# A change to a kernel

A Trainium2 kernel in raw Bass. Each change is traced through the code before it is run; then its result is given, and at the end why.

## The inputs

From the reference program:

~~~python
kernel_name = 'mk_seq_preln_d1_jaxref_r4_b75da5'
~~~

The reference program's inputs, by name, type and shape:

~~~text
L0_attn_x: float32 [4, 2048, 256]
L0_attn_Wq: float32 [256, 256]
L0_attn_bq: float32 [256]
L0_attn_Wk: float32 [256, 256]
L0_attn_bk: float32 [256]
L0_attn_Wv: float32 [256, 256]
L0_attn_bv: float32 [256]
L0_attn_Wo: float32 [256, 256]
L0_attn_bo: float32 [256]
L0_attn_prior_lambda: float32 []
L0_ffn_wqkv: float32 [2, 256, 1536]
L0_ffn_q_scale: float32 [2, 64]
L0_ffn_k_scale: float32 [2, 64]
L0_ffn_wo: float32 [2, 512, 256]
L0_ffn_ln_g: float32 [2, 256]
L0_ffn_ln_b: float32 [2, 256]
L0_ffn_w1: float32 [2, 256, 1364]
L0_ffn_b1: float32 [2, 1364]
L0_ffn_w2: float32 [2, 682, 256]
L0_ffn_b2: float32 [2, 256]
~~~

## The kernel

This version passes the check below. Parts that the changes do not touch are left out, as marked.

~~~python
from contextlib import ExitStack
import numpy as np
import concourse.bass as bass
from concourse import mybir
F32 = mybir.dt.float32
BF16 = mybir.dt.bfloat16
F32R = mybir.dt.float32r
ALU = mybir.AluOpType
ACT = mybir.ActivationFunctionType
X = mybir.AxisListType.X
NB, L, D = 4, 2048, 256
W = L // 128
NT = NB * W
EPS = 1e-5
LOWEST = -3.4028234663852886e38
HA, DA = 16, 16
# ... lines 17 to 19 left out
QPART = [0, 1, 2, 0, 1, 0]
KPART = [0, 0, 0, 1, 1, 2]
class Queue:
    def __init__(self, eng):
        self.eng, self.seen = eng, {}
    def wait_ge(self, sem, value):
        if self.seen.get(sem, 0) < value:
            self.eng.wait_ge(sem, value)
            self.seen[sem] = value
class Count:
    def __init__(self, sem):
        self.sem, self.n = sem, 0
    def on(self, inst, by=1):
        inst.then_inc(self.sem, by)
        self.n += by
        return self.n
class Phase:
    def __init__(self, nc, tag):
        self.nc, self.tag, self.ctx, self.held = nc, tag, ExitStack(), []
    def sem(self, name):
        self.held.append(self.nc.alloc_semaphore(f"{self.tag}_{name}"))
        return self.held[-1]
# ... lines 42 to 45 left out
    def sems(self, name, n):
        return [self.sem(f"{name}{i}") for i in range(n)]
# ... lines 48 to 61 left out
    one = prior()[0]
    g = np.zeros(d.shape, np.float32)
    near = np.abs(d) <= BAND
    g[near] = one[d[near] + BAND]
    return g
def windows(r0):
    a, e = max(r0 - BAND, 0), min(r0 - BAND + WIN, L)
    while a < e:
# ... lines 70 to 76 stand in the diff
    out = [(0, "v", j) for j in range(4)]
    for b in range(NB):
        if b:
# ... lines 80 to 86 stand in the diff
def first_units(j):
    return [("turned", 0, j, half) for half in range(2)] + [("project", 0, 0, j, n) for n in "qk"]
EARLY_VALUES = [("values", 0, j, half) for j in range(2) for half in range(2)]
def unit_steps():
    units = {}
    def plan(n, *what):
        while n in units:
            n += 1
        units[n] = what
# ... lines 96 to 98 left out
    for k, what in enumerate(("project", 0, 1, j, n) for j in range(4) for n in "qk"):
# ... lines 100 to 119 left out
def halves_of(n):
    return (1, 0) if n % W < W // 2 else (0, 1)
class Slots:
    def __init__(self):
        self.bank, self.n, self.held, self.turn = {}, [0] * 7, set(), 0
    def take(self, key, n_banks, hold=False):
        self.turn += 1
        while self.turn % n_banks in self.held:
            self.turn += 1
        i = self.turn % n_banks
        self.n[i] += 1
        self.bank[key] = (i, self.n[i])
        if hold:
# ... lines 133 to 138 stand in the diff
    ver, hT_end, n_hT = {}, {}, 0
    count = {k: {} for k in ("normed", "proj", "rstd")}
    def tick(kind, key):
        count[kind][key] = len(count[kind]) + 1
    def unit(what, n_banks):
        nonlocal n_hT
        if what[0] == "stats":
            tick("rstd", what)
            return
# ... lines 148 to 156 stand in the diff
        if what[0] == "project":
            tick("proj", what)
        if what[0] == "out_project":
            tick("rstd", what)
    for j in range(4):
        tick("rstd", ("stats", 0, j))
        for what in first_units(j):
            t.take(what, 7)
            tick("normed" if what[0] == "turned" else "proj", what)
# ... lines 166 to 203 stand in the diff
def attention(nc, xs, x1, a):
    ph = Phase(nc, "a")
    sb = ph.sb
    at = xs[:, (NB - 1) * W:NB * W, :]
    parts = {n: nc.dram_tensor(n + "_parts", [NB, 2, 3, 128, L], BF16, kind="Internal").ap() for n in "qk"}
    stage = [sb(f"stage{i}", [128, 3, 512], BF16) for i in range(4)]
    less, less_k = sb("less", [128, 512]), sb("less_k", [128, 512])
    qp = [sb(f"qp{i}", [128, L], BF16) for i in range(3)]
    kp = [sb(f"kp{i}", [128, L], BF16) for i in range(3)]
# ... lines 213 to 215 left out
    xc = [sb(f"xc{i}", [128, 4, D]) for i in range(2)]
    hT = [sb(f"hT{i}", [128, 2, 512]) for i in range(2)]
    wt = {n: sb("w" + n, [128, 2, D]) for n in "qkvo"}
    bias = {n: sb("b" + n, [128, 2]) for n in "qkv"}
    bo, bv_wide = sb("bo", [128, D]), sb("bv_wide", [128, 2, 128])
    ident = sb("ident", [128, 128])
    identb = sb("identb", [128, 128], BF16)
    gt = sb("gt", [96, WIN])
    gp = [sb(f"gp{i}", [96, WIN], BF16) for i in range(3)]
# ... lines 225 to 230 stand in the diff
    junk = sb("junk", [128, 512], BF16)
    sel = sb("sel", [96, 32], BF16)
    self32 = sb("self32", [96, 32])
    lam, lam4 = sb("lam", [128, 1]), sb("lam4", [128, 1])
    nh = sb("nh", [128, 4])
    st = sb("st", [128, 4, 6])
    mv, mv2 = sb("mv", [128, W, 2]), sb("mv2", [128, 4, 2])
    rs, rs2 = sb("rs", [128, W]), sb("rs2", [128, 4])
    ve = sb("ve", [128, 4])
    mx = [sb(f"mx{i}", [128, W, 4]) for i in range(2)]
    nm, r1 = sb("nm", [128, W]), sb("r1", [128, W])
    pk = sb("pk", [128, 3, W], BF16)
    row = sb("row", [48, 128], BF16)
    rc = sb("rc", [128, 4, 4])
    bank = [ph.ps(f"b{i}", [128, 512]) for i in range(3)]
    wide = [ph.ps(f"w{i}", [128, 1024]) for i in range(2)]
    po = ph.ps("po", [128, 512])
    banks = [x[:, :] for x in bank] + [wide[i][:, c:c + 512] for i in range(2) for c in (0, 512)]
    units = unit_steps()
    slot, before_main, ver, hT_end, count = attention_tables(units)
    chunks = load_chunks()
    where = {c: k for k, c in enumerate(chunks)}
# ... lines 253 to 258 stand in the diff
    s_whole, s_less, s_mid, s_lo = ph.sem("proj_whole"), ph.sem("proj_less"), ph.sem("proj_mid"), ph.sem("proj_lo")
    s_kless, s_kmid, s_klo = ph.sem("first_k_less"), ph.sem("first_k_mid"), ph.sem("first_k_lo")
    s_part = ph.sems("parts_stored", 4)
    s_ve, s_rstd, s_norm = ph.sem("ve"), ph.sem("rstd"), ph.sem("normed")
# ... lines 263 to 272 stand in the diff
    def split_done(m):
        if m <= FIRST and m % 2 == 0:
            return s_klo, m // 2
# ... lines 276 to 282 stand in the diff
            i, k = slot[key]
            if k > 1:
                pe.wait_ge(s_free[i], k - 1)
            if i > 2 and k == before_main[i] + 1:
                pe.wait_ge(s_exp[(i - 3) // 2], NS)
            return banks[i], s_full[i]
        def turned(what):
            _, b, j, half = what
            bk, full = claim(what)
            pe.wait_ge(s_ident, 16)
            pe.wait_ge(s_norm, count["normed"][what])
# ... lines 294 to 298 left out
        def hT_in(what, half_key):
            i, k = slot[half_key]
            pe.wait_ge(s_free[i], k)
            return hT[ver[what] % 2] if what in ver else hT0[half_key[2]]
        def project(what):
            _, b, c, j, n = what
            bk, full = claim(what)
            src = hT_in(what, ("turned", b, j, 1))
# ... lines 307 to 312 left out
        def values(what):
            _, b, j, half = what
            bk, full = claim(what)
            src = hT_in(what, ("turned", b, j, 1))
            pe.wait_ge(s_const, CONST)
# ... lines 318 to 324 left out
        def out_T(what):
            _, b, w0 = what
            bk, full = claim(what)
            i, k = slot["out", b * HA + HA - 1]
            pe.wait_ge(s_free[i], k)
            for i in range(2):
                for c in range(2):
                    m = eng.transpose(bk[:, c * 256 + i * 128:c * 256 + i * 128 + 128], at[:, w0 + i, c * 128:c * 128 + 128], ident[:, :])
            m.then_inc(full, 1)
        def out_project(what):
            _, b, w0 = what
            bk, full = claim(what)
            src = hT_in(what, ("out_T", b, w0))
# ... lines 338 to 345 left out
        def pass1(n, c):
            g, qb = divmod(n + LEAD, W)
            if g < NB * HA:
                s = g % 3
                bk, full = claim(("p1", g, qb, c))
                pe.wait_ge(s_pack[s], PACK * (g // 3 + 1))
# ... lines 352 to 355 left out
        def pass2(n, u):
            g, kb = divmod(n, W)
# ... lines 358 to 360 left out
            pe.wait_ge(s_row[s], 48 * (g // 3 + 1))
            if n:
                pe.wait_ge(s_exp[u], n)
            else:
                pe.wait_ge(s_free[3 + 2 * u], before_main[3 + 2 * u])
                pe.wait_ge(s_free[4 + 2 * u], before_main[4 + 2 * u])
                pe.wait_ge(s_setup, 3)
            banded = [w for q in range(4) for w in windows(kb * 128 + 32 * q) if w[0] // 2 == u]
            for c in range(2):
                for r in range(4):
                    o = kb * 128 + 32 * r
                    m = eng.matmul(wide[u][32 * r:32 * r + 32, c * 512:c * 512 + 512], kp[s][0:99, o:o + 32],
# ... lines 373 to 391 stand in the diff
            g, kb = divmod(n, W)
            b, h = divmod(g, HA)
            i, k = slot["values", b, 3, 1]
            pe.wait_ge(s_free[i], k)
            for u in halves_of(n):
                pe.wait_ge(s_exp[u], n + 1)
# ... lines 398 to 402 left out
            m.then_inc(s_pv, 1)
        def rows_T(what):
            bk, full = claim(what)
            pe.wait_ge(s_setup, 1)
            pe.wait_ge(s_pk, what[1] + 1)
            for o, n in ((0, 32), (32, 16)):
                m = eng.transpose(bk.bitcast(BF16)[o:o + n, 0:128], pk[:, :, :].rearrange("p a b -> p (a b)")[:, o:o + n], identb[:, :])
            m.then_inc(full, 1)
        def finish_T(what):
            bk, full = claim(what)
            pe.wait_ge(s_osb, what[1] + 1)
            for s in range(4):
                m = eng.transpose(bk[:, s * 128:s * 128 + 128], osb[:, s * 128:s * 128 + 128], ident[:, :])
            m.then_inc(full, 1)
# ... lines 417 to 419 left out
        for what in EARLY_VALUES:
            values(what)
        bk, full = claim("bias")
        pe.wait_ge(s_bvw, 1)
        pe.wait_ge(s_wo, 32)
        for c in range(2):
            m = eng.matmul(bk[:, 0:D], bv_wide[:, c, :], wt["o"][:, c, :], start=c == 0, stop=c == 1)
        m.then_inc(full, 1)
        pe.wait_ge(s_ones, 1)
        pe.wait_ge(s_nh, 2)
# ... lines 430 to 450 stand in the diff
        def hT_free(what):
            if ver.get(what, 0) > 2:
                i, k = slot[hT_end[ver[what] - 2]]
                act.wait_ge(s_full[i], k)
        def turned(what):
            half = what[3]
            i, k = slot[what]
            hT_free(what)
            act.wait_ge(s_full[i], k)
            h = hT[ver[what] % 2] if what in ver else hT0[what[2]]
            eng.activation(h[:, :, half * 256:half * 256 + 256], banks[i].rearrange("p (c n) -> p c n", c=2), ACT.Copy).then_inc(s_free[i], 1)
        def values(what):
            _, b, j, half = what
            i, k = slot[what]
            if b > 1:
                act.wait_ge(s_pv, S * (b - 1))
            act.wait_ge(s_full[i], k)
            w = 4 * j + 2 * half
            eng.activation(v[b % 2][:, w:w + 2, :, 0:DA], banks[i].rearrange("p (w h d) -> p w h d", w=2, d=DA), ACT.Copy).then_inc(s_free[i], 1)
        def out_T(what):
            o = (what[2] % 4) * 128
            i, k = slot[what]
            hT_free(what)
            act.wait_ge(s_full[i], k)
            eng.activation(hT[ver[what] % 2][:, :, o:o + 256], banks[i].rearrange("p (c n) -> p c n", c=2), ACT.Copy).then_inc(s_free[i], 1)
        def project(what):
            _, b, c, j, n = what
            i, k = slot[what]
            m = count["proj"][what]
            act.wait_ge(s_full[i], k)
            if m > 4:
                act.wait_ge(*split_done(m - 4))
                act.wait_ge(*stored(m - 4))
            eng.activation(tmp[(m - 1) % 4][:, :], banks[i], ACT.Identity, bias=bias[n][:, c:c + 1]).then_inc(s_whole, 1)
            eng.activation(stage[(m - 1) % 4][:, 0, :], banks[i], ACT.Identity, bias=bias[n][:, c:c + 1]).then_inc(s_free[i], 1)
        def pass2(n, u):
            if 0 <= n < NS:
                act.wait_ge(s_wide[u], n + 1)
# ... lines 489 to 494 stand in the diff
            for what in first_units(j):
                work[what[0]](what)
        for what in EARLY_VALUES:
            values(what)
        for n in range(-LEAD, NS + 1):
            for u in halves_of(n):
# ... lines 501 to 506 stand in the diff
                if g:
                    i, k = slot["out", g - 1]
                    act.wait_ge(s_full[i], k)
                eng.activation(osb[:, :], po[:, :], ACT.Copy).then_inc(s_osb, 1)
        for w0 in range(0, W, 2):
            out_T(("out_T", NB - 1, w0))
    def vector(eng):
        dve = Queue(eng)
        step = Count(s_dve)
        n_ve, junk_of = [0], []
        def variance(src):
            dve.wait_ge(s_rstd, n_ve[0])
            n_ve[0] += 1
            eng.tensor_scalar(ve[:, 0:src.shape[1]], src, EPS, None, ALU.add).then_inc(s_ve, 1)
        def stats(what):
            _, b, j = what
            src = xc_of((b, "v", j))
            dve.wait_ge(*x_in((b, "v", j)))
            if b > 1:
                dve.wait_ge(s_norm, count["normed"]["turned", b - 1, j, 1])
            for i in range(4):
                t = eng.bn_stats(st[:, i, :], src[:, i, :])
            dve.wait_ge(s_dve, step.on(t))
            for i in range(4):
                t = eng.bn_aggr(mv[:, 4 * j + i, :], st[:, i, :])
            dve.wait_ge(s_dve, step.on(t))
            variance(mv[:, 4 * j:4 * j + 4, 1])
        def normal(what):
            _, b, j, half = what
            x = xc_of((b, "v", j))
            dve.wait_ge(s_rstd, count["rstd"]["stats", b, j])
            dve.wait_ge(*x_in((b, "v", j)))
            for i in (2 * half, 2 * half + 1):
                w = 4 * j + i
                t = eng.tensor_scalar(x[:, i, :], x[:, i, :], mv[:, w, 0:1], rs[:, w:w + 1], ALU.subtract, ALU.mult)
            t.then_inc(s_norm, 1)
        def split_k(what):
            m = count["proj"][what]
            i, k = slot[what]
            z = stage[(m - 1) % 4]
            dve.wait_ge(s_whole, m)
            dve.wait_ge(s_free[i], k)
            if m > 2:
                dve.wait_ge(s_klo, m // 2 - 1)
            eng.tensor_tensor(less_k[:, :], tmp[(m - 1) % 4][:, :], z[:, 0, :], ALU.subtract).then_inc(s_kless, 1)
            dve.wait_ge(s_kless, m // 2)
# ... lines 553 to 558 stand in the diff
            i0 = w0 % 4
            x = xc_of(chunk(what))
            x2 = x[:, i0:i0 + 2, :]
            dve.wait_ge(s_xb, 4 * b + w0 // 4 + 1)
            dve.wait_ge(s_full[i], k)
            eng.tensor_tensor(x2, banks[i].rearrange("p (w d) -> p w d", d=D), x2, ALU.add).then_inc(s_free[i], 1)
            dve.wait_ge(s_free[i], k)
            for w in range(2):
                t = eng.bn_stats(st[:, w, :], x[:, i0 + w, :])
            dve.wait_ge(s_dve, step.on(t))
            if 8 * b + w0 // 2 > 1:
                dve.wait_ge(s_xs, 8 * b + w0 // 2 - 1)
            for w in range(2):
                t = eng.bn_aggr(mv2[:, i0 + w, :], st[:, w, :])
            dve.wait_ge(s_dve, step.on(t))
            variance(mv2[:, i0:i0 + 2, 1])
        def pass1(n, c):
            g, qb = divmod(n + LEAD, W)
# ... lines 577 to 579 left out
            dve.wait_ge(s_full[i], k)
            o = 512 * c - 128 * qb
            if -512 - BAND < o < 128 + BAND:
                if junk_of:
                    dve.wait_ge(*junk_of.pop())
                junk_of.append((s_free[i], k))
                t = eng.tensor_tensor_reduce(junk[:, :], banks[i], gw[:, o + WIDE0:o + WIDE0 + 512], 1.0, LOWEST, ALU.add, ALU.max, mx[g % 2][:, qb, c:c + 1])
            else:
                t = eng.tensor_reduce(mx[g % 2][:, qb, c:c + 1], banks[i], X, ALU.max)
# ... lines 589 to 609 stand in the diff
            i, k = slot[what]
            z = banks[i].rearrange("p (s j e) -> p s j e", s=4, j=4)
            dve.wait_ge(s_full[i], k)
            if g:
                i2, k2 = slot["out", g - 1]
                dve.wait_ge(s_free[i2], k2)
            t = step.on(eng.reciprocal(rc[:, :, :], z[:, :, :, DA]))
            if b and h == 0:
                i2, k2 = slot["out_T", b - 1, W - 2]
                dve.wait_ge(s_full[i2], k2)
# ... lines 620 to 638 stand in the diff
        eng.tensor_copy(identb[:, :], ident[:, :])
# ... lines 640 to 646 stand in the diff
        dve.wait_ge(s_dve, step.on(eng.tensor_copy(gp[1][:, :], g1)))
        dve.wait_ge(s_dve, step.on(eng.tensor_tensor(g2, g1, gp[1][:, :], ALU.subtract)))
        dve.wait_ge(s_dve, step.on(eng.tensor_copy(gp[2][:, :], g2)))
        for i in range(3):
            t = eng.tensor_copy(mt[32 * i:32 * i + 32, :], gp[i][32 * i:32 * i + 32, :])
        t.then_inc(s_setup, 1)
        i, k = slot["bias"]
        dve.wait_ge(s_full[i], k)
        dve.wait_ge(s_wo, 32)
        eng.tensor_tensor(bo[:, :], banks[i][:, 0:D], bo[:, :], ALU.add).then_inc(s_free[i], 1)
        dve.wait_ge(s_free[i], k)
        dve.wait_ge(s_setup, 3)
        after = None
        for n in range(-LEAD, NS + 1):
            pass1(n, 0)
            pass1(n, 1)
            if after:
                out_project(after)
                after = None
            pass1(n, 2)
            if n in units:
                if units[n][0] == "stats":
                    stats(units[n])
# ... lines 670 to 682 stand in the diff
        def rstd(dst, n):
            n_ve[0] += 1
            pool.wait_ge(s_ve, n_ve[0])
            eng.tensor_tensor(dst, ve[:, 0:n], nh[:, 0:n], ALU.pow).then_inc(s_rstd, 1)
        def project_lo(what):
            m = count["proj"][what]
# ... lines 689 to 692 left out
            pool.wait_ge(s_free[i], k)
            if n > 1:
                pool.wait_ge(s_lo, n - 1)
            eng.tensor_tensor(less[:, :], tmp[(m - 1) % 4][:, :], z[:, 0, :], ALU.subtract).then_inc(s_less, 1)
# ... lines 697 to 699 left out
            eng.tensor_tensor(z[:, 2, :], less[:, :], z[:, 1, :], ALU.subtract).then_inc(s_lo, 1)
        def normal(what):
            _, b, j, half = what
            x = xc_of((b, "v", j))
            pool.wait_ge(s_rstd, count["rstd"]["stats", b, j])
            pool.wait_ge(*x_in((b, "v", j)))
            for i in (2 * half, 2 * half + 1):
# ... lines 707 to 712 stand in the diff
            pool.wait_ge(s_free[i], k)
            pool.wait_ge(*x_in(key))
            x = xc_of(key)
            eng.tensor_tensor(x[:, :, :], x[:, :, :], bo[:, :].unsqueeze(1).to_broadcast([128, 4, D]), ALU.add).then_inc(s_xb, 1)
        def second(what):
            _, b, w0 = what
            i0 = w0 % 4
            rstd(rs2[:, i0:i0 + 2], 2)
            pool.wait_ge(s_rstd, count["rstd"][what])
            for w in range(2):
                t = eng.tensor_scalar(xs[:, b * W + w0 + w, :], xc_of(chunk(what))[:, i0 + w, :], mv2[:, i0 + w, 0:1], rs2[:, i0 + w:i0 + w + 1],
                                      ALU.subtract, ALU.mult)
            t.then_inc(s_xs, 1)
        eng.memset(nh[:, :], -0.5).then_inc(s_nh, 1)
        for i in range(2):
            t = eng.memset(v[i][:, :, :, DA:DA + 1], 1.0)
        t.then_inc(s_nh, 1)
# ... lines 730 to 741 stand in the diff
                if after[0] == "out_project":
                    second(after)
                after = None
            if n + 1 in units:
                if units[n + 1][0] == "turned":
                    normal(units[n + 1])
                if units[n + 1][0] == "out_T" and units[n + 1][2] % 4 == 0:
                    biased(units[n + 1][1], units[n + 1][2] // 4)
            if n in units:
                if units[n][0] == "stats":
# ... lines 752 to 761 stand in the diff
            if k < len(chunks):
                b, _, j = chunks[k]
                eng.dma_start(xc[k % 2][:, :, :], a["x"][b, j * 512:j * 512 + 512, :].rearrange("(w p) d -> p w d", p=128)).then_inc(s_x[k % 2], 16)
        def turned(what):
            _, b, j, half = what
            if half == 1:
                i, k = slot[what]
                if where[b, "v", j] + 2 < len(chunks):
                    sp.wait_ge(s_full[i], k)
                load(where[b, "v", j] + 2)
        def project(what):
            _, b, c, j, n = what
            m = count["proj"][what]
            sp.wait_ge(*split_done(m))
            eng.dma_start(parts[n][b, c, :, :, j * 512:j * 512 + 512].rearrange("t p n -> p t n"), stage[(m - 1) % 4][:, :, :]).then_inc(s_part[(m - 1) % 4], 16)
        def pack(g):
            b, h = divmod(g, HA)
            s, r0 = g % 3, 16 * (h % 8)
            m = count["proj"]["project", b, h // 8, 3, "k"]
            for k in range(m - 3, m + 1):
# ... lines 782 to 790 stand in the diff
            i, k = slot[what]
            sp.wait_ge(s_free[i], k)
            if g > 2:
                sp.wait_ge(s_wide[1], (g - 2) * W)
            for p in range(3):
                eng.dma_start(qp[s][96 + p:97 + p, :], row[16 * p:16 * p + 16, :]).then_inc(s_row[s], 16)
# ... lines 797 to 810 stand in the diff
                    sp.wait_ge(s_x1[k % 2], 16 * n_st)
                    sp.wait_ge(s_xs, b * 8 + w0 // 2 + 1)
                load(k + 2)
        def load_w(n, sem):
            eng.dma_start(wt[n][:, :, :], a["w" + n].rearrange("(c p) n -> p c n", p=128)).then_inc(sem, 16)
        load(0)
# ... lines 817 to 823 left out
        eng.dma_start(gw[:, :], a["wide"]).then_inc(s_const, 16)
        eng.dma_start(gt[:, :], a["prior"]).then_inc(s_const, 16)
        eng.dma_start(self32[:, :], a["sel"]).then_inc(s_const, 16)
# ... lines 827 to 829 left out
        for j in range(4):
            turned(("turned", 0, j, 1))
            for n in "qk":
                project(("project", 0, 0, j, n))
        pack(0)
        pack(1)
        after = norm = None
# ... lines 837 to 842 stand in the diff
            if after:
                if after[0] == "project":
                    project(after)
                else:
                    store(after)
                    norm = after
                after = None
            if n in units:
# ... lines 851 to 858 stand in the diff
            norm = ("out_project", NB - 1, w0)
# ... lines 860 to 865 stand in the diff
        block.scalar(scalar)
        block.vector(vector)
        block.gpsimd(gpsimd)
        block.sync(sync)
    ph.close()
HL, DL = 8, 64
NEG = -3.3895313892515355e38
FC, TAIL = 5, 42
ROUNDS = [(0, 112), (112, 15)]
PASSES = ((0, 0), (0, 1), (1, 0))
def rotary():
    half = np.arange(0, DL, 2, dtype=np.float32)
# ... lines 878 to 895 left out
def shift_in(eng, xs, dst, sem, g):
    t = 4 * g
    up = xs[:, t:t + 4, 128:256]
    for p, n in ROUNDS:
        eng.dma_start(dst[p + 1:p + 1 + n, :, :], up[p:p + n, :, :]).then_inc(sem, 16)
    o = int(t % W == 0)
    eng.dma_start(dst[0:1, o:4, :], xs[127:128, t - 1 + o:t + 3, 128:256]).then_inc(sem, 16)
def local_layer(nc, xs, layer, a):
    ph = Phase(nc, f"l{layer}")
# ... lines 905 to 924 left out
    nm, sm, rc = ([sb(f"{n}{i}", [128, HL]) for i in range(2)] for n in ("nm", "sm", "rc"))
# ... lines 926 to 929 left out
    S = [ph.ps(f"S{i}", [128, 512]) for i in range(2)]
# ... lines 931 to 935 left out
    s_ident, s_cq, s_cw = ph.sem("ident"), ph.sems("cq", 2), ph.sem("cw")
    s_sh, s_z, s_tab = ph.sems("sh", 2), ph.sem("zero_row"), ph.sems("tab", 3)
    s_wqh, s_wql, s_woh, s_wol = ph.sem("wq_hi"), ph.sem("wq_lo"), ph.sem("wo_hi"), ph.sem("wo_lo")
    s_mask, s_kT0, s_idb, s_nh = ph.sem("mask"), ph.sem("kT_zero"), ph.sem("identb"), ph.sem("nh")
    s_xT, s_qkv, s_qkT, s_sim, s_pT, s_pv, s_out = (ph.sem(n) for n in ("xT", "qkv", "qkT", "sim", "pT", "pv", "out"))
    s_xh, s_xl, s_qk, s_v, s_sq = (ph.sem(n) for n in ("x_hi", "x_lo", "qk", "v", "squares"))
    s_qh, s_ql, s_kh, s_kl = (ph.sem(n) for n in ("q_hi", "q_lo", "k_hi", "k_lo"))
    s_qs, s_ks = ph.sems("q_stacked", 2), ph.sems("k_stacked", 3)
    s_max, s_exp, s_rc, s_norm, s_half = (ph.sem(n) for n in ("max", "exp", "recip", "normed", "out_half"))
# ... lines 945 to 953 left out
    def tensor(eng):
        pe = Queue(eng)
        def x_T(t):
            g = t // 4
            src = [xs[:, t, 0:128], sh[g % 2][:, t % 4, :]]
# ... lines 959 to 990 left out
        def sim(t, pair):
# ... lines 992 to 1002 left out
            step = slots[-1] - slots[0] or 1
# ... lines 1004 to 1042 left out
        def on(f, t, *args):
            if 0 <= t < NT:
                f(t, *args)
# ... lines 1046 to 1064 left out
    def scalar(eng):
# ... lines 1066 to 1097 left out
        def sim(t, pair):
# ... lines 1099 to 1103 left out
            for h in range(2):
                hh = 2 * pair + h
                dst = p[t % 2][:, hh, :, :].rearrange("p k n -> p (k n)") if w else p[t % 2][:, hh, 1, :]
                src = s[:, h * 256:h * 256 + 256] if w else z[:, h, 1, :]
# ... lines 1108 to 1120 left out
        def on(f, t, *args):
            if 0 <= t < NT:
                f(t, *args)
# ... lines 1124 to 1217 left out
        def on(f, t, *args):
            if 0 <= t < NT:
                f(t, *args)
# ... lines 1221 to 1280 left out
        def on(f, t, *args):
            if 0 <= t < NT:
                f(t, *args)
# ... lines 1284 to 1294 left out
    def sync(eng):
        sp = Queue(eng)
# ... lines 1297 to 1302 left out
        def stack(t, n):
# ... lines 1304 to 1306 left out
            for h in range(2):
                rows = slice(64 * h, 64 * h + 64)
# ... lines 1309 to 1345 left out
def feed_forward(nc, xs, layer, last, x1, y, s_y, a):
    ph = Phase(nc, f"f{layer}")
# ... lines 1348 to 1351 left out
    r1, r2 = sb("r1", [128, 2, (2 * FC + 1) * 128]), sb("r2", [128, FC + 1, D])
# ... lines 1353 to 1359 left out
    mv, ve, rs = ([sb(f"{n}{i}", [128, 4, w]) for i in range(2)] for n, w in (("mv", 2), ("ve", 1), ("rs", 1)))
# ... lines 1361 to 1372 left out
    s_ident, s_c1, s_cw, s_nh = ph.sem("ident"), ph.sem("c1"), ph.sem("cw"), ph.sem("nh")
    s_w1h, s_w1l, s_w2h, s_w2l = ph.sem("w1_hi"), ph.sem("w1_lo"), ph.sem("w2_hi"), ph.sem("w2_lo")
    s_bias, s_b1 = ph.sem("bias"), ph.sem("b1")
    s_st, s_ve, s_rs, s_norm, s_T, s_hh, s_hl = (ph.sem(n) for n in ("stats", "var", "rstd", "normed", "turned", "h_hi", "h_lo"))
# ... lines 1377 to 1383 left out
    def tensor(eng):
        pe = Queue(eng)
        def turned(g, i):
# ... lines 1387 to 1480 left out
    def vector(eng):
# ... lines 1482 to 1495 left out
        def normal(g, i):
            s, t = g % 2, 4 * g + i
            dve.wait_ge(s_rs, g + 1)
            if g:
                dve.wait_ge(s_T, t - 3)
            for c, src in enumerate((xs[:, t, 0:128], sh[g % 3][:, i, :])):
                n = eng.tensor_scalar(hn[i][:, c * 128:c * 128 + 128], src, mv[s][:, i, 0:1], rs[s][:, i, :], ALU.subtract, ALU.mult)
            n.then_inc(s_norm, 1)
# ... lines 1504 to 1561 left out
    def gpsimd(eng):
# ... lines 1563 to 1568 left out
        def rstd(g):
            s = g % 2
            pool.wait_ge(s_ve, g + 1)
            eng.tensor_tensor(rs[s][:, :, 0], ve[s][:, :, 0], nh[:, :], ALU.pow).then_inc(s_rs, 1)
# ... lines 1573 to 1595 left out
    def sync(eng):
        sp = Queue(eng)
# ... lines 1598 to 1632 left out
def program(nc, a, y):
    x1 = nc.dram_tensor("x1", [NB, L, D], F32, kind="Internal").ap()
    with nc.sbuf_tensor("xs", [128, NT, D], F32) as xs, nc.semaphore("stored") as s_y:
# ... lines 1636 to 1639 left out
def kernel(**inputs):
# ... lines 1641 to 1646 left out
    rows = lambda x: np.concatenate([x[..., :FC * 128], tail(x[..., FC * 128:]), tail(x[..., FC * 128:])], -1)
    two = lambda x: np.stack(np.split(x, 2, -1), -1)
# ... lines 1649 to 1667 left out
~~~

## The check

Each version is built for the chip and then run in the instruction-level simulator with its race detector on. The run must end, and the outputs must be finite and agree with the reference within bounds. A version can fail by a data race, a semaphore race, a deadlock, NaN or inf, wrong values, a read of memory that it has not written, or a refusal by the build. The simulator fills memory that was never written with NaN and refuses most reads of bytes that still belong to an earlier tile.

## Change 1, to the kernel above

~~~diff
--- before.py
+++ after.py
@@ -70,7 +70,7 @@
         z = min(e, (a // 512 + 1) * 512)
         yield a // 512, a % 512, a - (r0 - BAND), z - a
         a = z
-LEAD = W + 3
+LEAD = W + 4
 S = HA * W
 NS = NB * S
 def load_chunks():
@@ -80,7 +80,8 @@
             out += [(b - 1, "o", j) for j in range(4)]
         if b + 1 < NB:
             out += [(b + 1, "v", j) for j in range(4)]
-    return out + [(NB - 1, "o", j) for j in range(4)]
+    return out + [(NB - 1, "o", j) for j in range(2)]
+LATE = [(NB - 1, "o", j) for j in range(2, 4)]
 def chunk_units(b, j):
     return ([("turned", b, j, half) for half in range(2)] + [("values", b, j, half) for half in range(2)]
             + [("project", b, c, j, n) for c in range(2) for n in "qk"])
@@ -133,6 +134,10 @@
             self.held.add(i)
     def drop(self, key):
         self.held.discard(self.bank[key][0])
+def rows_at(n):
+    return (n + LEAD) // W if (n + LEAD) % W == 1 and W < n + LEAD <= NS + 1 else 0
+def out_at(n):
+    return n // W if n % W == 1 and n > 1 else 0
 HOLDS = ("project", "values", "out_project")
 def attention_tables(units):
     t = Slots()
@@ -148,9 +153,9 @@
         if (what[0] == "turned" and what[3] == 0) or (what[0] == "out_T" and what[2] % 4 == 0):
             n_hT += 1
         if n_hT:
-            ver[what] = n_hT
+            ver[what] = ver[("out_T",) + what[1:]] if what[0] == "out_project" else n_hT
             if what[0] in HOLDS:
-                hT_end[n_hT] = what
+                hT_end[ver[what]] = what
         t.take(what, n_banks, what[0] in HOLDS)
     def rest(what):
         t.drop(what)
@@ -166,38 +171,38 @@
     for what in EARLY_VALUES:
         t.take(what, 7)
     t.take("bias", 7)
-    before_main = list(t.n)
-    after, todo, later = None, [], []
+    after = None
     for n in range(-LEAD, NS + 1):
-        todo, later = later, []
+        if n == 0:
+            before_main = list(t.n)
+        ring = 7 if n < 0 else 3
         g1, qb = divmod(n + LEAD, W)
         p1 = n + LEAD < NS
         for c in range(2):
             if p1:
-                t.take(("p1", g1, qb, c), 3)
+                t.take(("p1", g1, qb, c), ring)
         if after:
             rest(after)
             after = None
         if n + 1 in units and units[n + 1][0] == "turned":
             tick("normed", units[n + 1])
         if p1:
-            t.take(("p1", g1, qb, 2), 3)
+            t.take(("p1", g1, qb, 2), ring)
         if n in units:
-            unit(units[n], 3)
+            unit(units[n], ring)
             if units[n][0] in HOLDS:
                 after = units[n]
         if p1:
-            t.take(("p1", g1, qb, 3), 3)
-            if qb == W - 1:
-                later.append(("rows", g1))
-        if n > 0 and n % W == 0:
-            later.append(("out", n // W - 1))
-        for what in todo:
-            t.take(what, 3)
-    for what in later:
-        t.take(what, 3)
+            t.take(("p1", g1, qb, 3), ring)
+        if rows_at(n):
+            t.take(("rows", rows_at(n) - 1), ring)
+        if out_at(n):
+            t.take(("out", out_at(n) - 1), ring)
+    t.take(("out", NB * HA - 1), 3)
+    unit(("out_T", NB - 1, 0), 7)
     for w0 in range(0, W, 2):
-        unit(("out_T", NB - 1, w0), 7)
+        if w0 + 2 < W:
+            unit(("out_T", NB - 1, w0 + 2), 7)
         unit(("out_project", NB - 1, w0), 7)
         rest(("out_project", NB - 1, w0))
     return t.bank, before_main, ver, hT_end, count
@@ -225,6 +230,7 @@
     mt = sb("mt", [96, WIN], BF16)
     gw = sb("gw", [128, 512 + WIDE0 + 128])
     tmp = [sb(f"tmp{i}", [128, 512]) for i in range(4)]
+    late = {key: v[0][:, :, :, :].rearrange("p w h d -> p (w h d)")[:, i * 4 * D:(i + 1) * 4 * D].rearrange("p (w d) -> p w d", d=D) for i, key in enumerate(LATE)}
     hT0 = [x[:, :].rearrange("p (c n) -> p c n", c=2) for x in pr]
     osb = sb("osb", [128, 512])
     g1, g2 = osb[0:96, 0:WIN], osb[0:96, 256:256 + WIN]
@@ -253,6 +259,8 @@
     packs = {16 * (g - 2) + (7 if g % 8 == 0 else 1): g for g in range(2, NB * HA)}
     s_ident, s_wqk, s_wo, s_const, s_row = ph.sem("ident"), ph.sem("w_qk"), ph.sem("w_o"), ph.sem("const"), ph.sems("row", 3)
     s_x, s_x1, s_pack = ph.sems("x", 2), ph.sems("x1", 2), ph.sems("pack", 3)
+    s_late, s_x1_late, s_nm = ph.sems("late_x", 2), ph.sems("late_x1", 2), ph.sem("negative_max")
+    s_pkpart = ph.sem("max_part")
     s_full, s_free = ph.sems("full", 7), ph.sems("free", 7)
     s_wide, s_exp = ph.sems("wide", 2), ph.sems("exp", 2)
     s_pv, s_osb = ph.sem("pv"), ph.sem("osb")
@@ -263,10 +271,12 @@
     s_pk, s_xs, s_bvw, s_xb = ph.sem("pk"), ph.sem("xs_normed"), ph.sem("bv_wide"), ph.sem("x_biased")
     s_dve, s_setup, s_nh, s_ones = ph.sem("dve_step"), ph.sem("setup"), ph.sem("nh"), ph.sem("ones")
     def x_in(key):
+        if key in late:
+            return s_late[LATE.index(key)], 16
         k = where[key]
         return s_x[k % 2], 16 * (k // 2 + 1)
     def xc_of(key):
-        return xc[where[key] % 2]
+        return late[key] if key in late else xc[where[key] % 2][:, :, :]
     def chunk(what):
         return (what[1], "o", what[2] // 4)
     FIRST = 8
@@ -276,7 +286,7 @@
         return s_lo, (m + 1) // 2 if m <= FIRST else m - FIRST // 2
     def stored(m):
         return s_part[(m - 1) % 4], 16 * ((m + 3) // 4)
-    CONST, PACK = 16 * 6, 16 * 12
+    CONST, PACK = 16 * 6, 16 * 6
     def tensor(eng):
         pe = Queue(eng)
         def claim(key):
@@ -373,19 +383,17 @@
                                    qp[s][0:99, u * 1024 + c * 512:u * 1024 + c * 512 + 512], start=True, stop=True, skip_group_check=True)
             if not banded:
                 m.then_inc(s_wide[u], 1)
-        def band(n):
+        def band(n, u):
             if not 0 <= n < NS:
                 return
-            kb = n % W
-            for u in halves_of(n):
-                m = None
-                for q in range(4):
-                    for bk, c0, p0, n_ in windows(kb * 128 + 32 * q):
-                        if bk // 2 == u:
-                            o = wide[u][:, bk % 2 * 512:bk % 2 * 512 + 512]
-                            m = eng.matmul(o[32 * q:32 * q + 32, c0:c0 + n_], sel[:, :], mt[:, p0:p0 + n_], start=False, stop=True, skip_group_check=True)
-                if m:
-                    m.then_inc(s_wide[u], 1)
+            m = None
+            for q in range(4):
+                for bk, c0, p0, n_ in windows(n % W * 128 + 32 * q):
+                    if bk // 2 == u:
+                        o = wide[u][:, bk % 2 * 512:bk % 2 * 512 + 512]
+                        m = eng.matmul(o[32 * q:32 * q + 32, c0:c0 + n_], sel[:, :], mt[:, p0:p0 + n_], start=False, stop=True, skip_group_check=True)
+            if m:
+                m.then_inc(s_wide[u], 1)
         def pv(n):
             if not 0 <= n < NS:
                 return
@@ -430,21 +438,24 @@
         for n in range(-LEAD, NS + 1):
             pass1(n, 0)
             pass2(n, halves_of(n)[0])
+            band(n, halves_of(n)[0])
             pass1(n, 1)
             pass2(n, halves_of(n)[1])
+            band(n, halves_of(n)[1])
             pass1(n, 2)
-            band(n)
             pv(n - 1)
             if n in units and units[n][0] in work:
                 work[units[n][0]](units[n])
             pass1(n, 3)
-            if n + LEAD - 1 < NS and (n + LEAD) % W == 0 and n > -LEAD:
-                rows_T(("rows", (n + LEAD) // W - 1))
-            if n > 1 and n % W == 1:
-                finish_T(("out", n // W - 1))
+            if rows_at(n):
+                rows_T(("rows", rows_at(n) - 1))
+            if out_at(n):
+                finish_T(("out", out_at(n) - 1))
         finish_T(("out", NB * HA - 1))
+        out_T(("out_T", NB - 1, 0))
         for w0 in range(0, W, 2):
-            out_T(("out_T", NB - 1, w0))
+            if w0 + 2 < W:
+                out_T(("out_T", NB - 1, w0 + 2))
             out_project(("out_project", NB - 1, w0))
     def scalar(eng):
         act = Queue(eng)
@@ -489,6 +500,13 @@
                 if n > 1:
                     act.wait_ge(s_pv, n - 1)
                 eng.activation(pr[(2 * n + u) % NP][:, :], wide[u][:, :], ACT.Exp, scale=0.25).then_inc(s_exp[u], 1)
+        def rows_T(what):
+            g = what[1]
+            i, k = slot[what]
+            act.wait_ge(s_full[i], k)
+            if g:
+                act.wait_ge(s_row[(g - 1) % 3], 48 * ((g - 1) // 3 + 1))
+            eng.activation(row[:, :], banks[i].bitcast(BF16)[0:48, 0:128], ACT.Copy).then_inc(s_free[i], 1)
         act.wait_ge(s_wqk, 64)
         work = dict(turned=turned, values=values, out_T=out_T, project=project)
         for j in range(4):
@@ -501,6 +519,8 @@
                 pass2(n, u)
             if n in units and units[n][0] in work:
                 work[units[n][0]](units[n])
+            if rows_at(n):
+                rows_T(("rows", rows_at(n) - 1))
             if n > 0 and n % W == 0:
                 g = n // W - 1
                 act.wait_ge(s_pv, n)
@@ -553,6 +573,14 @@
             eng.tensor_copy(z[:, 1, :], less_k[:, :]).then_inc(s_kmid, 1)
             dve.wait_ge(s_kmid, m // 2)
             eng.tensor_tensor(z[:, 2, :], less_k[:, :], z[:, 1, :], ALU.subtract).then_inc(s_klo, 1)
+        def second(what):
+            _, b, w0 = what
+            i0 = w0 % 4
+            dve.wait_ge(s_rstd, count["rstd"][what])
+            for w in range(2):
+                t = eng.tensor_scalar(xs[:, b * W + w0 + w, :], xc_of(chunk(what))[:, i0 + w, :], mv2[:, i0 + w, 0:1], rs2[:, i0 + w:i0 + w + 1],
+                                      ALU.subtract, ALU.mult)
+            t.then_inc(s_xs, 1)
         def out_project(what):
             _, b, w0 = what
             i, k = slot[what]
@@ -589,21 +617,9 @@
             t.then_inc(s_free[i], 1)
             if (qb, c) == (W - 1, 3):
                 dve.wait_ge(s_free[i], k)
-                dve.wait_ge(s_dve, step.on(eng.tensor_reduce(nm[:, :], mx[g % 2][:, :, :], X, ALU.max, negate=True)))
                 if g:
-                    i, k = slot["rows", g - 1]
-                    dve.wait_ge(s_full[i], k)
-                dve.wait_ge(s_dve, step.on(eng.tensor_copy(pk[:, 0, :], nm[:, :])))
-                dve.wait_ge(s_dve, step.on(eng.tensor_tensor(r1[:, :], nm[:, :], pk[:, 0, :], ALU.subtract)))
-                dve.wait_ge(s_dve, step.on(eng.tensor_copy(pk[:, 1, :], r1[:, :])))
-                eng.tensor_tensor(pk[:, 2, :], r1[:, :], pk[:, 1, :], ALU.subtract).then_inc(s_pk, 1)
-        def rows_T(what):
-            g = what[1]
-            i, k = slot[what]
-            dve.wait_ge(s_full[i], k)
-            if g:
-                dve.wait_ge(s_row[(g - 1) % 3], 48 * ((g - 1) // 3 + 1))
-            eng.tensor_copy(row[:, :], banks[i].bitcast(BF16)[0:48, 0:128]).then_inc(s_free[i], 1)
+                    dve.wait_ge(s_pk, g)
+                eng.tensor_reduce(nm[:, :], mx[g % 2][:, :, :], X, ALU.max, negate=True).then_inc(s_nm, 1)
         def finish_T(what):
             g = what[1]
             b, h = divmod(g, HA)
@@ -620,19 +636,21 @@
             dve.wait_ge(s_dve, t)
             eng.tensor_tensor(at[:, :, h * DA:h * DA + DA].rearrange("p (j s) d -> p s j d", s=4), z[:, :, :, 0:DA],
                               rc[:, :, :].unsqueeze(3).to_broadcast([128, 4, 4, DA]), ALU.mult).then_inc(s_free[i], 1)
-        for i in range(3):
-            t = eng.memset(kp[i][96:99, :], 1.0)
-        eng.memset(po[:, :], 0.0).then_inc(s_ones, 1)
         stats(("stats", 0, 0))
         stats(("stats", 0, 1))
         for half in range(2):
             normal(("turned", 0, 0, half))
-        for j in range(1, 4):
+        for half in range(2):
+            normal(("turned", 0, 1, half))
+        for i in range(2):
+            eng.memset(kp[i][96:99, :], 1.0)
+        for j in range(2, 4):
+            stats(("stats", 0, j))
             for half in range(2):
                 normal(("turned", 0, j, half))
-            split_k(("project", 0, 0, j - 1, "k"))
-            if j < 3:
-                stats(("stats", 0, j + 1))
+            split_k(("project", 0, 0, j - 2, "k"))
+        eng.memset(kp[2][96:99, :], 1.0)
+        eng.memset(po[:, :], 0.0).then_inc(s_ones, 1)
         dve.wait_ge(s_const, CONST)
         eng.tensor_copy(bv_wide[:, :, :], bias["v"][:, :].unsqueeze(2).to_broadcast([128, 2, 128])).then_inc(s_bvw, 1)
         dve.wait_ge(s_ident, 16)
@@ -640,7 +658,8 @@
         eng.tensor_copy(sel[:, :], self32[:, :]).then_inc(s_setup, 1)
         dve.wait_ge(s_dve, step.on(eng.tensor_scalar(lam4[:, :], lam[:, :], 4.0, None, ALU.mult)))
         eng.tensor_scalar(gw[:, :], gw[:, :], lam4[:, :], None, ALU.mult).then_inc(s_setup, 1)
-        split_k(("project", 0, 0, 3, "k"))
+        for j in range(2, 4):
+            split_k(("project", 0, 0, j, "k"))
         dve.wait_ge(s_dve, step.on(eng.tensor_scalar(gt[:, :], gt[:, :], lam4[0:96, :], None, ALU.mult)))
         dve.wait_ge(s_dve, step.on(eng.tensor_copy(gp[0][:, :], gt[:, :])))
         dve.wait_ge(s_dve, step.on(eng.tensor_tensor(g1, gt[:, :], gp[0][:, :], ALU.subtract)))
@@ -670,13 +689,14 @@
                 if units[n][0] == "out_project":
                     after = units[n]
             pass1(n, 3)
-            if n + LEAD - 1 < NS and (n + LEAD) % W == 0 and n > -LEAD:
-                rows_T(("rows", (n + LEAD) // W - 1))
-            if n > 1 and n % W == 1:
-                finish_T(("out", n // W - 1))
+            if out_at(n):
+                finish_T(("out", out_at(n) - 1))
         finish_T(("out", NB * HA - 1))
         for w0 in range(0, W, 2):
             out_project(("out_project", NB - 1, w0))
+            if w0:
+                second(("out_project", NB - 1, w0 - 2))
+        second(("out_project", NB - 1, W - 2))
     def gpsimd(eng):
         pool = Queue(eng)
         n_ve = [0]
@@ -707,6 +727,21 @@
                 w = 4 * j + i
                 t = eng.tensor_scalar(x[:, i, :], x[:, i, :], mv[:, w, 0:1], rs[:, w:w + 1], ALU.subtract, ALU.mult)
             t.then_inc(s_norm, 1)
+        def rows(g):
+            pool.wait_ge(s_nm, g + 1)
+            if g:
+                i, k = slot["rows", g - 1]
+                pool.wait_ge(s_full[i], k)
+            for k in range(3):
+                src = r1 if k else nm
+                if k == 2:
+                    eng.tensor_tensor(pk[:, 2, :], r1[:, :], pk[:, 1, :], ALU.subtract).then_inc(s_pk, 1)
+                    continue
+                eng.tensor_copy(pk[:, k, :], src[:, :]).then_inc(s_pkpart, 1)
+                pool.wait_ge(s_pkpart, 3 * g + 2 * k + 1)
+                if k == 0:
+                    eng.tensor_tensor(r1[:, :], nm[:, :], pk[:, 0, :], ALU.subtract).then_inc(s_pkpart, 1)
+                    pool.wait_ge(s_pkpart, 3 * g + 2)
         def biased(b, j):
             i, k = slot["bias"]
             key = (b, "o", j)
@@ -730,12 +765,15 @@
         pool.wait_ge(s_nh, 1)
         rstd(rs[:, 0:4], 4)
         rstd(rs[:, 4:8], 4)
+        rstd(rs[:, 8:12], 4)
         for j in range(4):
             project_lo(("project", 0, 0, j, "q"))
-            if j < 2:
-                rstd(rs[:, 4 * j + 8:4 * j + 12], 4)
+            if j == 0:
+                rstd(rs[:, 12:16], 4)
         after = None
         for n in range(-LEAD, NS + 1):
+            if rows_at(n):
+                rows(rows_at(n) - 1)
             if after:
                 if after[0] == "project":
                     project_lo(after)
@@ -752,10 +790,10 @@
                     j = units[n][2]
                     rstd(rs[:, 4 * j:4 * j + 4], 4)
                 after = units[n] if units[n][0] in ("project", "out_project") else None
+        for j in range(4):
+            biased(NB - 1, j)
         for w0 in range(0, W, 2):
-            if w0 % 4 == 0:
-                biased(NB - 1, w0 // 4)
-            second(("out_project", NB - 1, w0))
+            rstd(rs2[:, w0 % 4:w0 % 4 + 2], 2)
     def sync(eng):
         sp = Queue(eng)
         def load(k):
@@ -782,9 +820,9 @@
                 sp.wait_ge(*stored(k))
             if g > 2:
                 sp.wait_ge(s_wide[1], (g - 2) * W)
-            for n, dst, order in (("q", qp[s], QPART), ("k", kp[s], KPART)):
-                for j, p in enumerate(order):
-                    eng.dma_start(dst[16 * j:16 * j + 16, :], parts[n][b, h // 8, p, r0:r0 + 16, :]).then_inc(s_pack[s], 16)
+            for p, j, n in ((0, 0, 3), (1, 3, 2), (2, 5, 1)):
+                eng.dma_start(qp[s][16 * j:16 * j + 16 * n, :], parts["q"][b, h // 8, 0:n, r0:r0 + 16, :]).then_inc(s_pack[s], 16)
+                eng.dma_start(kp[s][16 * j:16 * j + 16 * n, :], parts["k"][b, h // 8, p:p + 1, r0:r0 + 16, :].to_broadcast([n, 16, L])).then_inc(s_pack[s], 16)
         def rows_T(what):
             g = what[1]
             s = g % 3
@@ -797,14 +835,15 @@
         def store(what):
             _, b, w0 = what
             if w0 % 4 == 2:
-                k = where[b, "o", w0 // 4]
+                key = (b, "o", w0 // 4)
                 for w in (w0 - 2, w0):
                     i, n = slot["out_project", b, w]
                     sp.wait_ge(s_free[i], n)
-                eng.dma_start(x1[b, (w0 - 2) * 128:(w0 + 2) * 128, :].rearrange("(w p) d -> p w d", p=128), xc[k % 2][:, :, :]).then_inc(s_x1[k % 2], 16)
+                done = s_x1_late[LATE.index(key)] if key in late else s_x1[where[key] % 2]
+                eng.dma_start(x1[b, (w0 - 2) * 128:(w0 + 2) * 128, :].rearrange("(w p) d -> p w d", p=128), xc_of(key)).then_inc(done, 16)
         def second(what):
             _, b, w0 = what
-            if w0 % 4 == 2:
+            if w0 % 4 == 2 and (b, "o", w0 // 4) in where:
                 k = where[b, "o", w0 // 4]
                 n_st = sum(1 for c in chunks[:k + 1] if c[1] == "o" and where[c] % 2 == k % 2)
                 if k + 2 < len(chunks):
@@ -837,6 +876,10 @@
         for n in range(-LEAD, NS + 1):
             if n in packs:
                 pack(packs[n])
+            if n == (NB - 1) * S + 8:
+                sp.wait_ge(s_pv, (NB - 1) * S)
+                for i, (b, _, j) in enumerate(LATE):
+                    eng.dma_start(late[b, "o", j], a["x"][b, j * 512:j * 512 + 512, :].rearrange("(w p) d -> p w d", p=128)).then_inc(s_late[i], 16)
             if norm:
                 second(norm)
                 norm = None
@@ -851,8 +894,8 @@
                 if units[n][0] == "turned":
                     turned(units[n])
                 after = units[n] if units[n][0] in ("project", "out_project") else None
-            if n + LEAD - 1 < NS and (n + LEAD) % W == 0 and n > -LEAD:
-                rows_T(("rows", (n + LEAD) // W - 1))
+            if rows_at(n):
+                rows_T(("rows", rows_at(n) - 1))
         for w0 in range(0, W, 2):
             if norm:
                 second(norm)
@@ -860,6 +903,7 @@
             store(norm)
         second(norm)
         for s in range(2):
+            sp.wait_ge(s_x1_late[s], 16)
             sp.wait_ge(s_x1[s], 16 * sum(1 for c in chunks if c[1] == "o" and where[c] % 2 == s))
     with nc.Block() as block:
         block.tensor(tensor)
~~~

### Trace

1. Hunks in order.
- `LEAD` goes from 19 to 20.
- The last two "o" chunks leave `chunks` for `LATE`.
- `rows_at` and `out_at` are added.
- In the table, `ver` of an out_project comes from its out_T, the ring is 7 for n < 0, `before_main` is taken at n = 0, and the tail order is new.
- `late` aliases `v[0]`. New semaphores are `s_late`, `s_x1_late`, `s_nm` and `s_pkpart`.
- `PACK` is 6*16, from merged DMAs.
- `band(n, u)` follows each pass2.
- The rows evacuation moves from DVE to ACT, and the split of `nm` moves from DVE to Pool.
- The prologue of DVE and Pool is reordered.
- The tail `second` moves to DVE.
- SP loads and stores the late chunks.

2. `rows_at`: n + 20 = 17 gives n = -3 and rows 0. n + 20 = 1025 gives rows 63. That makes 64 calls, the same on PE, ACT, Pool and SP. `out_at` gives n = 17 → out 0 up to n = 1009 → out 62, and out 63 is explicit. The table takes p1 c3, then rows, then out; PE issues them in that order. Row g arrives at n = 16g - 3, and pass2 of g starts at 16g behind `pe.wait_ge(s_row[s], ...)`.

3. Pool `rows(g)` count. The copy of `nm` makes `s_pkpart` 3g+1, awaited. The r1 subtract makes 3g+2, awaited. The copy of r1 makes 3g+3, and the wait is 3g + 2*1 + 1 = 3g+3. Then pk[2] raises `s_pk`. The counts agree for g = 0, 1 and 63.

4. Can `nm`, `r1`, `pk` or `row` be overwritten early? DVE writes `nm` for g after `dve.wait_ge(s_pk, g)`, which means rows(g-1) has finished. Pool rewrites pk and r1 after `s_full` of rows g-1; that transpose itself waited on `s_pk` ≥ g. ACT rewrites `row` after `s_row[(g-1) % 3]` reaches 48*((g-1)//3+1). `mx[g%2]` is rewritten by group g+2. That comes after DVE's wait at the end of g+1 on `s_pk` ≥ g+1, hence after the reduce of g. All four are ordered.

5. Are the moved operations legal? Pool touches only SBUF (nm, r1, pk), and mixed fp32/bf16 operands already occur in `project_lo`. ACT reads bf16 from PSUM; the Trainium skill's PSUM page allows reads of any dtype there. The output `row` is in SBUF. Rows 0 at n = -3 may land in a wide bank, where `bitcast` acts on a column slice with a unit inner step; nothing printed forbids that.

6. Could the rows chain deadlock? At n = -3 Pool needs `s_nm` 1, which DVE raises at n = -5. PE then needs `s_pk` 1, ACT needs PE, and SP needs ACT. Nothing earlier on these queues needs later work. DVE at the end of g waits on rows(g-1), fourteen steps older.

7. Ring 7 before the main loop: pass2 at n = 0 waits `s_free[3+2u]` and `s_free[4+2u]` at `before_main`, now counted at n = 0, so every wide-bank use is covered. The last project before the main loop, taken at n = -5, is freed by ACT, which depends only on earlier splits and stores. In the tail, the first use of a wide bank has k = before_main+1 and waits `s_exp` ≥ NS.

8. Band: pass2(n,u) leaves `s_wide[u]` alone when `banded` is non-empty, and band(n,u) increments once over the same windows. One increment per (n,u) remains. Band follows pass2 on TensorE, where the skill says matmuls complete in program order.

9. Pack. The old lists are q 0,1,2,0,1,0 and k 0,0,0,1,1,2. New (0,0,3): q rows 0–47 from parts 0–2, k part 0 three times. (1,3,2): q rows 48–79 from parts 0,1, k part 1 twice. (2,5,1): q part 0, k part 2. The layout is identical, and six DMAs make 96 = PACK. Destination [48, L] faces source [3, 16, L]: element counts match, and the row DMA already pairs [1, 2048] with [16, 128]. Repeats are in the source only, which the DMA page permits.

10. DVE prologue. Stats 2 needs load(2), which SP issues in turned(0), needing only normal 0. SP then waits `s_klo` 1 from split_k(0), which DVE reaches after normal 2. Stats 3 needs load(3), issued after SP's project of j = 0, so after `s_klo` 1, which DVE has already raised. Pool's third rstd needs stats 2; its fourth follows project_lo(q0) and needs stats 3. ACT at m = 7 needs `s_lo` 2, and at m = 8 `s_klo` 2; both come without a cycle. Splits 3 and 4 come after the constants, whose printed loads precede SP's project loop. The po memset still follows all kp memsets and raises `s_ones`.

11. Late buffers: does anything still use `v[0]`? Batch 2 uses it, batch 3 uses v[1]. SP at n = 776 waits `s_pv` ≥ 768, so pv(767) is complete; ACT's writes and Pool's ones come before it through PE's waits. Two chunks need 2048 elements, and v[0] has at least 16*16*17 = 4352. Its dtype is in left-out lines. Sibling `pr` serves as `hT0` beside fp32 hT tiles, which suggests fp32. The fill is awaited by `biased` through `s_late` 16, and DVE's add waits `s_xb`.

12. Chunks: 30 remain. (3,"o",0) and (3,"o",1) are 28 and 29, loaded by second of (2, 10) and (2, 14). `where` is never indexed with a late key: `x_in`, `xc_of`, `store` and `second` all test first. The final waits cover `s_x1_late` 16 each.

13. Tail versions: T0, T2 have V; T4, T6 have V+1; T8 has V+2. Out_project 2 is hT_end[V], and PE issues it before T8, so ACT's `hT_free` is met. With ring 7, T8's bank was last T2's, already freed by ACT.

14. Tail `second` on DVE: order op0, op2, sec0, op4, sec2, op6. op2 waits `s_xs` 24 (Pool's last), op4 waits 25 (sec0), op6 waits 26 (sec2), each already issued. Pool's rstd for w0 = 4 overwrites rs2[0:2] only after `s_ve` of op4, which follows the wait for 25. Both engines' increments of `s_xs` are therefore ordered. Writing xs over `at` rows w0-2 follows out_T(w0-2), through `s_full` of its out_project.

15. No fault followed from any step. The riskiest new access is the DMA into `v[0]`; `sp.wait_ge(s_pv, (NB - 1) * S)` closes its ordering. What remains is the unseen dtype of `v` and the bitcast of a wide slice. The forecast is that the version passes.

Verdict before the run: it passes the check (chance of passing: 79 in 100).

### Result

The version passed the check. It also gave the right result on a Trainium2 chip.

## Why change 1 passed

A near version failed with a data race:

~~~text
RaceCondition: Serialization hazard (Pool instruction with Q7 core 6 writing SBUF partitions 96-111 then Pool instruction with Q7 core 0 writing SBUF partitions 96-111): the earlier instruction is Pool instruction #7 and engine Pool is only synchronized with Pool instructions through #5 when the current instruction issues; two Q7 cores both reading, or both writing, the same 16 SBUF partitions at the same time can corrupt data and hang the Pool engine (seen on trn2 hardware). Make the Pool engine wait for the earlier instruction's completion before it issues the current one.
Earlier instruction:
[cut]
~~~

From that version to this one:

~~~diff
--- before.py
+++ after.py
@@ -435,5 +435,5 @@
         m.then_inc(full, 1)
         pe.wait_ge(s_ones, 1)
-        pe.wait_ge(s_nh, 3)
+        pe.wait_ge(s_nh, 2)
         for n in range(-LEAD, NS + 1):
             pass1(n, 0)
@@ -643,4 +643,6 @@
         for half in range(2):
             normal(("turned", 0, 1, half))
+        for i in range(2):
+            eng.memset(kp[i][96:99, :], 1.0)
         for j in range(2, 4):
             stats(("stats", 0, j))
@@ -648,4 +650,5 @@
                 normal(("turned", 0, j, half))
             split_k(("project", 0, 0, j - 2, "k"))
+        eng.memset(kp[2][96:99, :], 1.0)
         eng.memset(po[:, :], 0.0).then_inc(s_ones, 1)
         dve.wait_ge(s_const, CONST)
@@ -761,9 +764,5 @@
         t.then_inc(s_nh, 1)
         pool.wait_ge(s_nh, 1)
-        for i in range(3):
-            t = eng.memset(kp[i][96:99, :], 1.0)
-            if i == 0:
-                rstd(rs[:, 0:4], 4)
-        t.then_inc(s_nh, 1)
+        rstd(rs[:, 0:4], 4)
         rstd(rs[:, 4:8], 4)
         rstd(rs[:, 8:12], 4)
~~~

The easiest place to break was the prologue, where `kp[i][96:99, :]` is set to 1.0. Here DVE does it, with `eng.memset(kp[i][96:99, :], 1.0)` for two tiles and `eng.memset(kp[2][96:99, :], 1.0)` later. Both precede `eng.memset(po[:, :], 0.0).then_inc(s_ones, 1)` on DVE's strict FIFO queue, and PE waits `pe.wait_ge(s_ones, 1)`.

The near version put the memsets on Pool. A Pool operand that starts at partition 96 has its first 16 partitions served by Q7 core 0, while an operand that starts at 0 has 96 to 111 served by core 6. The message states the rule: two cores may not write the same 16 partitions at once, even at different bytes, unless Pool waits for the earlier instruction.

Pool waited only `pool.wait_ge(s_nh, 1)`, which covers the `nh` memset. The pair is likely the second `v` memset, as #7, followed by the `kp[0]` memset; "only synchronized ... through #5" fits that, but the operands are cut.

With the memsets on DVE, every printed Pool operand starts at partition 0, so each core keeps its own partitions. `s_nh` then gets two increments, matching `pe.wait_ge(s_nh, 2)`.

The trace in hindsight. No step weighed the Q7 partition map, so the real risk was closed only indirectly: step 10 noted that the po memset follows all kp memsets, which settles their ordering toward PE but not why they belong on DVE.

Step 13 is false where it says "T8's bank was last T2's". The takes run T0, T2, P0, T4, P2, T6, P4, T8, with P an out_project, so the seventh after T0 lands on T0's bank. ACT has freed that one too, so the conclusion stands.

Step 11 guessed the dtype of `v` from left-out lines, and step 5 left the bitcast of a wide-bank slice open. The build and the right result settle the first for this kernel; the second does not arise here, since rows 0 lands in bank 1, not in a wide bank.

To carry over. When a prologue memset on a few partitions moves to Pool, check its start partition against the other Pool instructions that start elsewhere, and require a completion wait or an explicit drain between those in which two Q7 cores both write the same 16 partitions.
